# A change to a kernel

A Trainium2 kernel in raw Bass. Each change is traced through the code before it is run; then its result is given, and at the end why.

## The inputs

From the reference program:

~~~python
kernel_name = 'mk_xattn_ffn_d1_seqx_r4_1ac5d1'
~~~

The reference program's inputs, by name, type and shape:

~~~text
x: float32 [8, 256, 512]
ctx_2048: float32 [8, 256, 512]
_lenS2: int32 [8]
L0_xattn_w_q: float32 [512, 512]
L0_xattn_b_q: float32 [512]
L0_xattn_w_k: float32 [512, 512]
L0_xattn_b_k: float32 [512]
L0_xattn_w_v: float32 [512, 512]
L0_xattn_b_v: float32 [512]
L0_xattn_w_k_img: float32 [512, 512]
L0_xattn_b_k_img: float32 [512]
L0_xattn_w_v_img: float32 [512, 512]
L0_xattn_b_v_img: float32 [512]
L0_xattn_w_o: float32 [512, 512]
L0_xattn_b_o: float32 [512]
L0_xattn_g_q: float32 [512]
L0_xattn_g_k: float32 [512]
L0_xattn_g_k_img: float32 [512]
L0_ffn_router_weight: float32 [8, 512]
L0_ffn_router_bias: float32 [8]
L0_ffn_gate_up_proj: float32 [8, 512, 1024]
L0_ffn_gate_up_proj_bias: float32 [8, 1024]
L0_ffn_down_proj: float32 [8, 512, 512]
L0_ffn_down_proj_bias: float32 [8, 512]
~~~

## The kernel

This version passes the check below. Parts that the changes do not touch are left out, as marked.

~~~python
from contextlib import ExitStack
import numpy as np
import concourse.bass as bass
from concourse import mybir
F32 = mybir.dt.float32
F32R = mybir.dt.float32r
BF16 = mybir.dt.bfloat16
U32 = mybir.dt.uint32
I32 = mybir.dt.int32
ALU = mybir.AluOpType
ACT = mybir.ActivationFunctionType
AX = mybir.AxisListType.X
B = 8
S = 256
D = 512
NH = 16
# ... lines 17 to 20 left out
LN_EPS = 1e-5
# ... lines 22 to 24 left out
LIMIT = 7.0
NT = 23
ER = 2048
RW = 520
SKIP = 4096
TR = NE * ER // 128
GW = 2048
DW = 2056
def program(nc, x, ctxT, wqkvo, bias, bd3, rwT, wga, wgb, wd, cst, cm, out):
# ... lines 34 to 38 left out
    with ExitStack() as top:
# ... lines 40 to 48 left out
        def pe(fn, *waits):
            return op("tensor", fn, *waits)
        def dve(fn, *waits):
            return op("vector", fn, *waits)
        def act(fn, *waits):
            return op("scalar", fn, *waits)
        def pool(fn, *waits):
            return op("gpsimd", fn, *waits)
        def dma(eng, key, fn, *waits):
            if key not in dsem:
                dsem[key] = top.enter_context(nc.semaphore(f"d_{key}"))
# ... lines 60 to 63 left out
        def load(key, dst, src, *waits, eng="sync"):
            return dma(eng, key, lambda e: e.dma_start(dst, src), *waits)
        def sb(ctx, name, shape, dt=F32):
            return ctx.enter_context(nc.sbuf_tensor(name, shape, dt))
        bank = [top.enter_context(nc.psum_tensor(f"bank{i}", [128, 512], F32)) for i in range(8)]
        free = [[] for _ in range(8)]
        ident = sb(top, "ident", [128, 128])
# ... lines 71 to 75 left out
        half = sb(top, "half", [128, 2])
# ... lines 77 to 81 left out
        t_rw = load("rw", rw[:], rwT)
# ... lines 83 to 102 left out
        def mm3(o, lh, ll, rh, rl):
            def emit(e):
                n = len(lh)
                last = None
                for c in range(n):
                    for j, (a, b) in enumerate(((lh[c], rh[c]), (lh[c], rl[c]), (ll[c], rh[c]))):
                        last = nc.tensor.matmul(o, a, b, start=(c == 0 and j == 0), stop=(c == n - 1 and j == 2))
                return last
            return emit
        def transposes(o, src, n, np_=128, w=128):
            def emit(e):
                for k in range(n):
                    last = nc.tensor.transpose(o[:, k * np_:(k + 1) * np_], src[:, k * w:(k + 1) * w],
# ... lines 116 to 118 left out
        def split_psum(hi, lo, src, ready, *waits):
            th = act(lambda e: e.activation(hi, src, ACT.Copy), ready, *waits)
            tl = dve(lambda e: e.tensor_tensor(lo, src, hi.bitcast(F32), ALU.subtract), th)
# ... lines 122 to 131 left out
        with ExitStack() as ctx:
            WH = [sb(ctx, f"wh{i}", [128, C * D], F32R) for i in range(3)] + [whi3]
# ... lines 134 to 163 left out
            def load_batch(b):
                p = b % 2
                x_in[b] = load(f"x{p}", xt[p][:], x[b * S:(b + 1) * S, :].rearrange("(t p) d -> p t d", p=128), x_free[p])
                c_in[b] = load(f"c{p}", cr[p][:], ctxT[b], *c_free[p])
# ... lines 168 to 170 left out
            def load_w(i, p, *waits):
                return load(f"w{p}", wraw[p][:], wqkvo[i], *waits)
            def split_w(i, p, ready):
                th = act(lambda e: e.activation(WH[i][:], wraw[p][:], ACT.Copy), ready)
                tl = dve(lambda e: e.tensor_tensor(WL[i][:], wraw[p][:], WH[i][:].bitcast(F32), ALU.subtract), th)
# ... lines 176 to 193 left out
            def layer_norm(b):
                p = b % 2
                for t in range(2):
                    s_ = dve(lambda e, t=t: e.bn_stats(st6[:, t, :], xt[p][:, t, :]), x_in[b], ln_free[0])
                for t in range(2):
                    a_ = dve(lambda e, t=t: e.bn_aggr(mv[:, t, :], st6[:, t, :]), s_)
                v_ = dve(lambda e: e.tensor_scalar(ve[:], mv[:, :, 1], LN_EPS, None, ALU.add), a_)
                r_ = pool(lambda e: e.tensor_tensor(rs[:], ve[:], half[:], ALU.pow), v_, t_half)
                for t in range(2):
                    n_ = dve(lambda e, t=t: e.tensor_scalar(hn[t][:], xt[p][:, t, :], mv[:, t, 0:1], rs[:, t:t + 1],
                                                            ALU.subtract, ALU.mult), r_, hn_free[t])
                    ln_t[(b, t)] = n_
                ln_free[0] = n_
                x_free[p] = n_
            ln_free = [None]
            ln_t = {}
            def ln_transposes(b):
                p = b % 2
                for t in range(2):
# ... lines 213 to 216 left out
                    th, tl = split_psum(hth[p][:, :, t * 128:(t + 1) * 128], htl[p][:, :, t * 128:(t + 1) * 128],
# ... lines 218 to 220 left out
            def ctx_split(b):
                p = b % 2
                th = act(lambda e: e.activation(cth[p][:], cr[p][:], ACT.Copy), c_in[b], ct_free[p])
                tl = dve(lambda e: e.tensor_tensor(ctl[p][:], cr[p][:], cth[p][:].bitcast(F32), ALU.subtract), th)
# ... lines 225 to 235 left out
            def bd_split():
                th = act(lambda e: e.activation(bdh[:], bdr[:], ACT.Copy), t_bd)
                tl = dve(lambda e: e.tensor_tensor(bdl[:], bdr[:], bdh[:].bitcast(F32), ALU.subtract), th)
                tm = dve(lambda e: e.tensor_scalar(bdl[:], bdl[:], ML, None, ALU.mult), tl, t_cm)
                return dve(lambda e: e.scalar_tensor_tensor(out=bds[:], in0=bdh[:].bitcast(F32), scalar=MH, in1=bdl[:],
                                                            op0=ALU.mult, op1=ALU.add), tm)
# ... lines 242 to 245 left out
            def project(b, kind, t):
# ... lines 247 to 259 left out
                g = pe(mm3(bank[k][:], lh, ll, rh, rl), *ready, *w_t[kind], *free[k])
                if kind == 2:
                    a = dve(lambda e: e.tensor_tensor(vt[p][:, t * D:(t + 1) * D], bank[k][:], bi[2][:], ALU.add),
                            g, b_in, vt_free[p])
                    free[k] = [a]
# ... lines 265 to 267 left out
                a = dve(lambda e: e.tensor_tensor(pf[u][:], bank[k][:], bi[kind][:], ALU.add), g, b_in, pf_free[u])
                free[k] = [a]
                s_ = act(lambda e: e.activation(sqj[:], pf[u][:], ACT.Square, accum_out=ss[u][:]), a)
                m_ = dve(lambda e: e.tensor_scalar(ss[u][:], ss[u][:], 1.0 / D, RMS_EPS, ALU.mult, ALU.add), s_)
                r_ = pool(lambda e: e.tensor_tensor(sr[u][:], ss[u][:], half[:, 0:1], ALU.pow), m_, t_half)
                return g, (u, r_)
            def normalise(kind, u, r_):
                return dve(lambda e: e.scalar_tensor_tensor(out=pf[u][:], in0=pf[u][:], scalar=sr[u][:, 0:1],
                                                            in1=bi[3 + kind][:], op0=ALU.mult, op1=ALU.mult), r_)
            def to_heads(b, kind, t, u, n_):
                k = tbank()
                g = pe(transposes(bank[k], pf[u], 4), n_, *free[k])
                pf_free[u] = g
                src = bank[k][:].rearrange("p (c n) -> p c n", c=4)
                th, tl = split_psum(qth[kind][:, :, t * 128:(t + 1) * 128], qtl[kind][:, :, t * 128:(t + 1) * 128],
                                    src, g, qt_free[kind])
                free[k] = [th, tl]
                return th, tl
            def store_heads(b, kind, th, tl):
                dst = (qs if kind == 0 else ks)[b]
                for n, (tile, tok) in enumerate(((qth[kind], th), (qtl[kind], tl))):
                    for h4 in range(4):
                        o = dst[n].rearrange("d (h m) -> d h m", h=4)[:, h4, :]
                        i = tile[32 * h4:32 * h4 + 32, :, :].bitcast(F32).rearrange("p c n -> p (c n)")
                        z = load(f"s{kind}", o, i, tok)
                qt_free[kind] = z
# ... lines 294 to 304 stand in the diff
                gq, q1 = project(b, 0, 1)
                ht_free[p] = gq
# ... lines 307 to 309 left out
                if b + 1 < B:
                    ln_transposes(b + 1)
                gv, vv = project(b, 2, 1)
                ct_free[p] = gv
                vt_free[p] = v_out[b] = load(f"v{p}", vs[b], vt[p][:], vv)
                nk1 = normalise(1, *k1)
                store_heads(b, 0, *to_heads(b, 0, 1, q1[0], nq1))
# ... lines 317 to 324 stand in the diff
            over_a = [(done[n], count[n]) for n in ("tensor", "vector", "scalar", "gpsimd")] + \
                     [(dsem[k], dcount[k]) for k in ("s0", "s1", "v0", "v1")]
        with ExitStack() as ctx:
            qst = [sb(ctx, f"qst{i}", [128, NH, S], F32R) for i in range(3)]
# ... lines 329 to 335 stand in the diff
            oh_ = [sb(ctx, f"oh{i}", [128, C, S], F32R) for i in range(2)]
            ol_ = [sb(ctx, f"ol{i}", [128, C, S], F32R) for i in range(1)]
            xb = [sb(ctx, f"xb{i}", [128, D]) for i in range(2)]
            hr = [sb(ctx, f"hr{i}", [128, RW]) for i in range(2)]
            h2t = sb(ctx, "h2t", [128, 512])
            st6B = sb(ctx, "st6b", [128, 6])
# ... lines 342 to 347 stand in the diff
            ixf = sb(ctx, "ixf", [128, 2, 8])
            oht = sb(ctx, "oht", [128, 2, 2, NE])
# ... lines 350 to 355 left out
            M = sb(ctx, "M", [128, 2, NE], BF16)
# ... lines 357 to 363 left out
            st_in = {}
            st_free = [over_a, over_a, over_a]
            v_in = {}
            one_t = []
            for i in range(3):
                one_t.append(dve(lambda e, i=i: e.memset(kst[i][96:97, :, :].bitcast(F32), 1.0), *(over_a if i == 0 else ())))
            def load_stacks(b):
                i = b % 3
                w = list(st_free[i])
                for n, (dst, src, tok, part) in enumerate(((qst, qs, q_out, (0, 0, 1)), (kst, ks, k_out, (0, 1, 0)))):
                    for quad, plane in enumerate(part):
                        st_in[b] = load(f"st{i}", dst[i][32 * quad:32 * quad + 32, :, :].bitcast(F32)
                                        .rearrange("p h n -> p (h n)"), src[b][plane], tok[b], *w)
                v_in[b] = load(f"vb{i}", vb[i][:], vs[b], v_out[b], *w)
            mx_t = {}
            nm_t = {}
            m_in = {}
            mx_free = [over_a, over_a]
            def head(b, cb, h4):
                return h4 * 4 + cb
            def score_max(b, n):
                cb, h4 = divmod(n, 4)
                s_ = head(b, cb, h4)
                i = b % 3
                k = n % 2
                def emit(e):
                    for t in range(2):
                        last = nc.tensor.matmul(bank[k][:, t * 256:(t + 1) * 256],
                                                qst[i][0:96, s_, t * 128:(t + 1) * 128], kst[i][0:96, s_, :],
# ... lines 393 to 419 stand in the diff
            def probs(b, n):
                cb, h4 = divmod(n, 4)
                s_ = head(b, cb, h4)
                i = b % 3
                k = 2 + n % 2
                u = pn[0] % 6
                pn[0] += 1
                def emit(e):
                    for t in range(2):
                        last = nc.tensor.matmul(bank[k][:, t * 256:(t + 1) * 256],
# ... lines 430 to 436 stand in the diff
                return g
            o_t = {}
# ... lines 439 to 441 left out
            def values(b, g4):
                k = 4 + gn[0] % 2
                f = gn[0] % 2
                gn[0] += 1
                us = [pt_t[(b, 4 * g4 + j)] for j in range(4)]
                def emit(e):
                    for half_ in range(2):
                        for t in range(2):
                            for j in range(4):
                                lhs = onef[:] if half_ else vb[b % 3][:, t * D + g4 * 128 + 32 * j:t * D + g4 * 128 + 32 * j + 32]
                                last = nc.tensor.matmul(bank[k][32 * j:32 * j + 32, half_ * 256:half_ * 256 + 256], lhs,
                                                        pt[us[j][0]][:, t * 256:(t + 1) * 256],
                                                        start=(t == 0), stop=(t == 1))
                    return last
                g = pe(emit, *[u[1] for u in us], v_in[b], t_onef, *free[k])
                for u in us:
                    pt_free[u[0]] = g
                r_ = dve(lambda e: e.reciprocal(rec[0][:], bank[k][:, 256:512]), g)
                m_ = dve(lambda e: e.tensor_tensor(of[f][:], bank[k][:, 0:256], rec[0][:], ALU.mult), r_, of_free[f])
                free[k] = [m_]
                h_ = act(lambda e: e.activation(oh_[b % 2][:, g4, :], of[f][:], ACT.Copy), m_, o_free[b % 2])
                l_ = pool(lambda e: e.tensor_tensor(ol_[0][:, g4, :], of[f][:], oh_[b % 2][:, g4, :].bitcast(F32),
                                                    ALU.subtract), h_, o_free[(b + 1) % 2])
                of_free[f] = l_
                o_t[b] = (h_, l_)
                return g
            xb_free = [None, None]
            xb_in = {}
            hr_free = [None, None]
# ... lines 471 to 475 left out
            def load_x(b):
                for t in range(2):
# ... lines 478 to 484 stand in the diff
                rl = [wlo3[:, c * D:(c + 1) * D] for c in range(C)]
                g = pe(mm3(bank[k][:], lh, ll, rh, rl), *o_t[b], *w_t[3], *free[k])
                if t == 1:
                    o_free[b % 2] = g
                p_ = pool(lambda e: e.tensor_tensor(xb[t][:], xb[t][:], bo[:], ALU.add), xb_in[(b, t)], b_in)
                a_ = dve(lambda e: e.tensor_tensor(xb[t][:], bank[k][:], xb[t][:], ALU.add), g, p_)
                free[k] = [a_]
# ... lines 492 to 524 stand in the diff
                for t in range(2):
                    m_ = dve(lambda e, t=t: e.max(m8[:, t, :], lg[:, t, :]), c_)
                d_ = dve(lambda e: e.tensor_tensor(dd[:], m8[:, :, 1], m8[:, :, 0], ALU.subtract), m_)
                e_ = act(lambda e: e.activation(ee[:], dd[:], ACT.Exp), d_)
                for t in range(2):
                    i_ = dve(lambda e, t=t: e.max_index(ix[:, t, :], m8[:, t, :], lg[:, t, :]), m_)
                f_ = dve(lambda e: e.tensor_copy(ixf[:], ix[:]), i_)
                o_ = dve(lambda e: e.tensor_tensor(oht[:], IOTA, ixf[:, :, 0:2].unsqueeze(3).to_broadcast([128, 2, 2, NE]),
                                                   ALU.is_equal), f_)
                M_ = dve(lambda e: e.tensor_tensor(M[:], oht[:, :, 0, :], oht[:, :, 1, :], ALU.add), o_, rk[0])
                s_ = dve(lambda e: e.tensor_scalar(se[:], ee[:], 1.0, None, ALU.add), e_)
                w_ = dve(lambda e: e.reciprocal(wa[:], se[:]), s_)
                w2_ = dve(lambda e: e.tensor_tensor(wb[:], ee[:], wa[:], ALU.mult), w_)
                for t in range(2):
                    a_ = dve(lambda e, t=t: e.tensor_scalar(tmp8[:, t, :], oht[:, t, 0, :], wa[:, t:t + 1], None, ALU.mult), w_)
                for t in range(2):
                    y_ = dve(lambda e, t=t: e.scalar_tensor_tensor(out=hr[t][:, 512:520], in0=oht[:, t, 1, :],
                                                                   scalar=wb[:, t:t + 1], in1=tmp8[:, t, :],
                                                                   op0=ALU.mult, op1=ALU.add), a_, w2_, *([hr_free[t]]))
                for t in range(2):
                    z_ = dve(lambda e, t=t: e.tensor_copy(sc3[:, t, 0, :].bitcast(F32R), hr[t][:, 512:520]), y_, s3_free[0])
                for t in range(2):
                    z1 = dve(lambda e, t=t: e.tensor_copy(sc3[:, t, 1, :], sc3[:, t, 0, :]), z_)
                    z2 = dve(lambda e, t=t: e.tensor_tensor(sc3[:, t, 2, :], hr[t][:, 512:520], sc3[:, t, 0, :], ALU.subtract), z_)
                return M_, y_, z2
# ... lines 550 to 556 stand in the diff
                    nc.tensor.matmul(r[:, 8:16], tri[:], M[:, 1, :], start=True, stop=False)
                    nc.tensor.matmul(r[:, 8:16], ones[:], M[:, 0, :], start=False, stop=True)
                    nc.tensor.matmul(r[:, 16:24], ones[:], M[:, 0, :], start=True, stop=False)
                    return nc.tensor.matmul(r[:, 16:24], ones[:], M[:, 1, :], start=False, stop=True)
                g = pe(emit, M_, t_tri, t_ones, *free[k])
                rk[0] = g
                p_ = dve(lambda e: e.tensor_tensor(pos[:], bank[k][:, 0:16].rearrange("p (t e) -> p t e", t=2),
                                                   run[:].unsqueeze(1).to_broadcast([128, 2, NE]), ALU.add), g, t_run, run_t[0])
                n_ = dve(lambda e: e.tensor_tensor(run[:], bank[k][:, 16:24], run[:], ALU.add), p_)
                run_t[0] = n_
                free[k] = [n_]
                q_ = dve(lambda e: e.tensor_tensor(pr[:], oht[:], pos[:].unsqueeze(2).to_broadcast([128, 2, 2, NE]), ALU.mult), p_)
                r_ = dve(lambda e: e.tensor_reduce(sl[:], pr[:].rearrange("p t j e -> p (t j) e"), AX, ALU.add), q_)
                i_ = dve(lambda e: e.tensor_copy(si[b % 2][:], sl[:]), r_, si_free[b % 2])
                for t in range(2):
                    for j in range(2):
                        n = 2 * t + j
                        z = dma("gpsimd", f"sc{b % 2}", lambda e, n=n, t=t: e.indirect_dma_start(
                            slot, bass.IndirectOffsetOnAxis(ap=si[b % 2][:, n:n + 1], axis=0),
                            TOK[:, 2 * b + t:2 * b + t + 1], None), i_, t_slot)
                    hr_free[t] = load(f"hr{t}", hb[b * S + t * 128:b * S + (t + 1) * 128, :], hr[t][:], y_)
# ... lines 578 to 584 stand in the diff
                                                   sc3[:, t, :, :].rearrange("p a e -> p (a e)"), ident[:])
                    return last
                g = pe(emit, z2, *free[k])
                s3_free[0] = g
# ... lines 589 to 595 stand in the diff
                    free[k] = [d_]
                    xb_free[t] = d_
                    ob_free[t] = load(f"ob{t}", out[b * S + t * 128:b * S + (t + 1) * 128, :], ob[t][:], d_)
                s3t_free[0] = g
                base_out.append(ob_free[0])
                base_out.append(ob_free[1])
# ... lines 602 to 639 stand in the diff
        with ExitStack() as ctx:
            raw = [sb(ctx, f"raw{i}", [128, DW]) for i in range(3)]
            wh = [sb(ctx, f"eh{i}", [128, 3, GW], F32R) for i in range(2)]
            wl = [sb(ctx, f"el{i}", [128, 3, GW], F32R) for i in range(2)]
            gb = [sb(ctx, f"gb{i}", [128, 8]) for i in range(2)]
# ... lines 645 to 647 left out
            ga = [sb(ctx, f"ga{i}", [128, S]) for i in range(2)]
            up = [sb(ctx, f"up{i}", [128, S]) for i in range(2)]
# ... lines 650 to 658 left out
            tab = sb(ctx, "tab", [2 * NT, 128])
            ids = sb(ctx, "ids", [128, 2 * NT])
            ti = sb(ctx, "ti", [128, 2 * NT], U32)
# ... lines 662 to 667 left out
            b8 = sb(ctx, "b8", [128, NT, NE])
            Ei = sb(ctx, "Ei", [128, NT])
            ohE = sb(ctx, "ohE", [128, NT, NE])
            e0 = sb(ctx, "e0", [128, 1])
            pd = sb(ctx, "pd", [128, NT])
            gx = sb(ctx, "gx", [128, 2 * NT], U32)
            wx = sb(ctx, "wx", [128, NT], U32)
            ba = sb(ctx, "ba", [128, NT])
            def bc(ap, n):
                return ap.unsqueeze(2).to_broadcast([128, NT, n])
            def ch(fn, *w):
                last[0] = dve(fn, last[0], *w)
                return last[0]
            last = [run_t[0]]
            ch(lambda e: e.tensor_tensor(cn[:], run[:], EBASE, ALU.subtract), *over_b)
            ch(lambda e: e.tensor_scalar(ci[:], cn[:], 255.0, None, ALU.add))
            ch(lambda e: e.tensor_scalar(cj[:], ci[:], 8, None, ALU.logical_shift_right))
            ch(lambda e: e.tensor_copy(nt[:], cj[:]))
            ch(lambda e: e.tensor_tensor_scan(en[:], onef[:, 0:NE], nt[:], 0.0, ALU.mult, ALU.add), t_onef)
            ch(lambda e: e.tensor_tensor(sn[:], en[:], nt[:], ALU.subtract))
            ch(lambda e: e.tensor_tensor(b8[:], TI8, en[:].unsqueeze(1).to_broadcast([128, NT, NE]), ALU.is_ge))
            ch(lambda e: e.tensor_reduce(Ei[:], b8[:], AX, ALU.add))
            ch(lambda e: e.tensor_tensor(ohE[:], IT8, bc(Ei[:], NE), ALU.is_equal))
            ch(lambda e: e.tensor_scalar(gj[:], en[:], SPT, None, ALU.is_le))
            ch(lambda e: e.tensor_reduce(gk[:, 0:1], gj[:], AX, ALU.add))
            ch(lambda e: e.tensor_scalar(gj[:], IO8, gk[:, 0:1], None, ALU.is_equal))
            ch(lambda e: e.tensor_tensor(gj[:], gj[:], sn[:], ALU.mult))
            ch(lambda e: e.tensor_reduce(gk[:, 1:2], gj[:], AX, ALU.add))
            ch(lambda e: e.tensor_scalar(gk[:, 2:3], gk[:, 0:1], float(ER // 128), SPR, ALU.mult, ALU.add))
            ch(lambda e: e.scalar_tensor_tensor(out=gk[:, 3:4], in0=gk[:, 1:2], scalar=-2.0, in1=gk[:, 2:3],
                                                op0=ALU.mult, op1=ALU.add))
            ch(lambda e: e.tensor_scalar(gk[:, 2:3], gk[:, 3:4], float(TR), None, ALU.min))
            t_gi = ch(lambda e: e.tensor_copy(gi[:], gk[:, 2:3]))
            t_tab = dma("gpsimd", "tab", lambda e: e.indirect_dma_start(
                tab[:], None, slot.rearrange("(a n) o -> a (n o)", n=128),
                bass.IndirectOffsetOnAxis(ap=gi[0:2 * NT, :], axis=0)), t_gi, *over_b)
            ch(lambda e: e.tensor_scalar(e0[:], Ei[:, 0:1], -float(NE), None, ALU.add))
            ch(lambda e: e.tensor_scalar(pd[:], Ei[:], float(NE), e0[:, 0:1], ALU.is_equal, ALU.mult))
            ch(lambda e: e.tensor_tensor(Ei[:], Ei[:], pd[:], ALU.add))
            ch(lambda e: e.tensor_tensor(ohE[:], IT8, bc(Ei[:], NE), ALU.is_equal))
            ch(lambda e: e.tensor_scalar(ba[:], Ei[:], 128.0, PIDX, ALU.mult, ALU.add))
            t_wx = ch(lambda e: e.tensor_copy(wx[:], ba[:]))
            g_ids = pe(lambda e: nc.tensor.transpose(bank[0][:, 0:2 * NT], tab[:], ident[0:2 * NT, 0:2 * NT]), t_tab, *free[0])
            ch(lambda e: e.tensor_copy(ids[:], bank[0][:, 0:2 * NT]), g_ids)
            free[0] = [last[0]]
            t_ti = ch(lambda e: e.tensor_copy(ti[:], ids[:]))
# ... lines 714 to 720 stand in the diff
            w_ok = {}
            rn = [0]
# ... lines 723 to 730 left out
            def fetch_w(i, part):
                src = (wga, wgb, wd)[part]
                n = GW if part < 2 else DW
                z = gather(f"raw{part}", raw[part][:, 0:n], src, wx[:, i:i + 1], t_wx, *(raw_free[part] or ()),
                           *(over_b if i == 0 else ()))
                w_in[(i, part)] = z
            w_in = {}
# ... lines 738 to 749 stand in the diff
            x_ok = {}
            xh_free = [None, None]
            ww_free = [None, None]
            ww_t = {}
            def turn_x(i):
                p = i % 2
                for r in range(2):
                    k = 4 + r
                    g = pe(transposes(bank[k], xs[p][:, r, :], 4), xs_in[i], *free[k])
                    th, tl = split_psum(xh[p][:, :, r * 128:(r + 1) * 128], xl[p][:, :, r * 128:(r + 1) * 128],
                                        bank[k][:].rearrange("p (c n) -> p c n", c=4), g, xh_free[p])
                    free[k] = [th, tl]
                a_ = dve(lambda e: e.tensor_tensor(pw[:], xs[p][:, :, 512:520],
                                                   ohE[:, i, :].unsqueeze(1).to_broadcast([128, 2, NE]), ALU.mult), xs_in[i])
                ww_t[i] = dve(lambda e: e.tensor_reduce(ww[p][:], pw[:], AX, ALU.add), a_, ww_free[p])
                xs_free[p] = [g, a_]
                x_ok[i] = (th, tl)
# ... lines 767 to 769 left out
            up_free = [None, None]
            sg_free = [None, None]
            mn = [0]
            def gate_up(i, m):
# ... lines 774 to 778 left out
                def emit(e):
                    for h in range(2):
                        o = bank[k][:, h * 256:(h + 1) * 256]
                        for c in range(C):
                            off = (c % 2) * 1024 + h * 512 + m * 128
                            lh = wh[p][:, c // 2, off:off + 128]
# ... lines 785 to 787 left out
                            last_ = nc.tensor.matmul(o, ll, xh[p][:, c, :], start=False, stop=(c == C - 1))
                    return last_
# ... lines 790 to 805 stand in the diff
                ga_free[q] = z_
                up_free[q] = z_
                sg_free[q] = l_
                a_ok[i] = (h_, l_)
            ys_free = [None, None]
            add_t = [None]
            def down(i, r):
                p = i % 2
                k = 6 + r
                lh = [ah[p][:, c, r * 128:(r + 1) * 128] for c in range(C)]
                ll = [al[p][:, c, r * 128:(r + 1) * 128] for c in range(C)]
                rh = [wh[p][:, 2, c * D:(c + 1) * D] for c in range(C)]
                rl = [wl[p][:, 2, c * D:(c + 1) * D] for c in range(C)]
                g = pe(mm3(bank[k][:], lh, ll, rh, rl), *a_ok[i], *w_ok[(i, 2)], *free[k])
# ... lines 820 to 826 stand in the diff
            def add_rows(i, toks):
                p = i % 2
                prev = add_t[0]
                for r in range(2):
                    z = dma("gpsimd", f"add{p}", lambda e, r=r: e.indirect_dma_start(
                        out, bass.IndirectOffsetOnAxis(ap=ti[:, 2 * i + r:2 * i + r + 1], axis=0), ys[r][:], None,
                        bounds_check=T - 1, oob_is_err=False, compute_op=ALU.add), toks[r], t_ti, *(prev or base_out))
                for r in range(2):
                    ys_free[r] = z
                add_t[0] = [z]
            fetch_x(0)
            for part in range(3):
                fetch_w(0, part)
            fetch_x(1)
            for part in range(3):
                split_expert(0, part)
            turn_x(0)
            for part in range(3):
                fetch_w(1, part)
# ... lines 846 to 860 stand in the diff
                            fetch_x(i + 2)
                        split_expert(i + 1, 1)
                        if i + 2 < NT:
                            fetch_w(i + 2, 1)
                    gate_up(i, 2)
                    if i + 1 < NT:
                        split_expert(i + 1, 2)
                        if i + 2 < NT:
# ... lines 869 to 872 left out
        def drive(name):
            def body(e):
                seen = {}
                for fn, waits, sem, n in queues[name]:
                    for s, v in waits:
                        if seen.get(id(s), 0) < v:
# ... lines 879 to 888 left out
def constants():
# ... lines 890 to 901 left out
    i = np.arange(NT)
    cm[:, 136:136 + 8 * NT] = np.repeat(i, 8)
    cm[:, 320:320 + 8 * NT] = np.tile(np.arange(8), NT)
# ... lines 905 to 940 left out
~~~

## The check

Each version is built for the chip and then run in the instruction-level simulator with its race detector on. The run must end, and the outputs must be finite and agree with the reference within bounds. A version can fail by a data race, a semaphore race, a deadlock, NaN or inf, wrong values, a read of memory that it has not written, or a refusal by the build. The simulator fills memory that was never written with NaN and refuses most reads of bytes that still belong to an earlier tile. The race detector takes semaphore waits and drains, with what follows from them, as order. Queue order serves between TensorE's matmuls and transposes, except in the row-tile case below; on another engine it does not order a compute instruction's write after an earlier compute instruction's read, whatever the distance. It also counts as data races, when nothing orders them, two engines on one PSUM bank and 32-partition quadrant, reads included; two matmuls from different row tiles of one tiling mode into one bank and quadrant; and two Pool instructions in which different Q7 cores both read or both write the same 16 partitions, the cores being counted from each operand's start partition. A wait on an engine's compute instruction covers its earlier compute instructions. Most reads of SBUF or PSUM bytes last written under another tensor's name are refused, padding included.

## Change 1, to the kernel above

~~~diff
--- before.py
+++ after.py
@@ -294,11 +294,13 @@
                 (q_out if kind == 0 else k_out)[b] = z
             for b in range(B):
                 p = b % 2
-                if b + 1 < B:
-                    layer_norm(b + 1)
+                if 0 < b and b + 1 < B:
+                    load_batch(b + 1)
                 _, q0 = project(b, 0, 0)
                 _, k0 = project(b, 1, 0)
                 nq0 = normalise(0, *q0)
+                if b + 1 < B:
+                    layer_norm(b + 1)
                 _, _ = project(b, 2, 0)
                 nk0 = normalise(1, *k0)
                 to_heads(b, 0, 0, q0[0], nq0)
@@ -317,8 +319,6 @@
                 if b + 1 < B:
                     ctx_split(b + 1)
                 store_heads(b, 1, *to_heads(b, 1, 1, k1[0], nk1))
-                if b + 2 < B:
-                    load_batch(b + 2)
                 if b == 0:
                     later[0]()
                     t_bds = bd_split()
@@ -329,7 +329,7 @@
             kst = [sb(ctx, f"kst{i}", [128, NH, S], F32R) for i in range(3)]
             vb = [sb(ctx, f"vb{i}", [128, 2 * D]) for i in range(3)]
             mx = [sb(ctx, f"mx{i}", [128, 2, NH]) for i in range(2)]
-            nm = [sb(ctx, f"nm{i}", [NH, 2, 128]) for i in range(2)]
+            nm = [sb(ctx, f"nm{i}", [8, 2, 128]) for i in range(2)]
             pt = [sb(ctx, f"pt{i}", [128, 512]) for i in range(6)]
             rec = [sb(ctx, f"rec{i}", [128, S]) for i in range(1)]
             of = [sb(ctx, f"of{i}", [128, S]) for i in range(2)]
@@ -342,6 +342,8 @@
             mvB = sb(ctx, "mvb", [128, 2])
             veB = sb(ctx, "veb", [128, 1])
             rsB = sb(ctx, "rsb", [128, 1])
+            nmB = sb(ctx, "nmb", [128, 1])
+            nm_free = [None]
             lg = sb(ctx, "lg", [128, 2, NE])
             m8 = sb(ctx, "m8", [128, 2, 8])
             ix = sb(ctx, "ix", [128, 2, 8], U32)
@@ -393,27 +395,27 @@
                                                 start=True, stop=True)
                     return last
                 g = pe(emit, st_in[b], *free[k])
-                d_ = dve(lambda e: e.tensor_reduce(mx[b % 2][:, :, s_], bank[k][:].rearrange("p (t n) -> p t n", t=2),
+                d_ = dve(lambda e: e.tensor_reduce(mx[b % 2][:, :, n], bank[k][:].rearrange("p (t n) -> p t n", t=2),
                                                    AX, ALU.max), g, *mx_free[b % 2])
                 free[k] = [d_]
-                mx_t[b] = d_
-            def send_max(b):
-                k = ubank()
+                mx_t[(b, n // 8)] = d_
+            def send_max(b, half_):
+                k = 7
                 def emit(e):
                     for t in range(2):
-                        last = nc.tensor.transpose(bank[k][0:NH, t * 128:(t + 1) * 128], mx[b % 2][:, t, :], ident[:])
+                        last = nc.tensor.transpose(bank[k][0:8, t * 128:(t + 1) * 128],
+                                                   mx[b % 2][:, t, 8 * half_:8 * half_ + 8], ident[:])
                     return last
-                g = pe(emit, mx_t[b], *free[k])
-                mx_free[b % 2] = [g]
-                a_ = act(lambda e: e.activation(nm[b % 2][:].rearrange("h t n -> h (t n)"), bank[k][0:NH, 0:256],
-                                                ACT.Copy, scale=-1.0), g, m_in.get(b - 2))
+                g = pe(emit, mx_t[(b, half_)], *free[k])
+                if half_:
+                    mx_free[b % 2] = [g]
+                a_ = act(lambda e: e.activation(nm[half_][:].rearrange("h t n -> h (t n)"), bank[k][0:8, 0:256],
+                                                ACT.Copy, scale=-1.0), g, m_in.get((b - 1, half_)))
                 free[k] = [a_]
-                m_in[b] = load(f"m{b % 2}", qst[b % 3][96:97, :, :].bitcast(F32),
-                               nm[b % 2][:].rearrange("h t n -> h (t n)"), a_)
-            ub = [0]
-            def ubank():
-                ub[0] += 1
-                return 6 + (ub[0] - 1) % 2
+                row = qst[b % 3][96:97, :, :].bitcast(F32).rearrange("p (h c) n -> p c h n", c=4)
+                for j in range(2):
+                    m_in[(b, half_)] = load(f"m{half_}", row[:, 2 * half_ + j, :, :],
+                                            nm[half_][4 * j:4 * j + 4, :, :].rearrange("h t n -> h (t n)"), a_)
             pt_free = [None] * 6
             pt_t = {}
             pn = [0]
@@ -430,7 +432,7 @@
                                                 kst[i][0:97, s_, t * 128:(t + 1) * 128], qst[i][0:97, s_, :],
                                                 start=True, stop=True)
                     return last
-                g = pe(emit, st_in[b], m_in[b], one_t[2], *free[k])
+                g = pe(emit, st_in[b], m_in[(b, n // 8)], one_t[2], *free[k])
                 a_ = act(lambda e: e.activation(pt[u][:], bank[k][:], ACT.Exp, scale=SCALE), g, pt_free[u])
                 free[k] = [a_]
                 pt_t[(b, n)] = (u, a_)
@@ -478,7 +480,7 @@
                     xb_in[(b, t)] = load(f"xb{t}", xb[t][:], x[b * S + t * 128:b * S + (t + 1) * 128, :], xb_free[t],
                                          *(over_a if b == 0 else ()))
             def out_project(b, t):
-                k = ubank()
+                k = 6 + t
                 lh = [oh_[b % 2][:, c, t * 128:(t + 1) * 128] for c in range(C)]
                 ll = [ol_[0][:, c, t * 128:(t + 1) * 128] for c in range(C)]
                 rh = [whi3[:, c * D:(c + 1) * D] for c in range(C)]
@@ -492,33 +494,37 @@
                 s_ = dve(lambda e: e.bn_stats(st6B[:], xb[t][:]), a_)
                 s_ = dve(lambda e: e.bn_aggr(mvB[:], st6B[:]), s_)
                 v_ = dve(lambda e: e.tensor_scalar(veB[:], mvB[:, 1:2], LN_EPS, None, ALU.add), s_)
-                r_ = pool(lambda e: e.tensor_tensor(rsB[:], veB[:], half[:, 0:1], ALU.pow), v_)
-                h_ = dve(lambda e: e.tensor_scalar(hr[t][:, 0:512], xb[t][:], mvB[:, 0:1], rsB[:, 0:1],
-                                                   ALU.subtract, ALU.mult), r_, hr_free[t])
+                r_ = pool(lambda e: e.tensor_tensor(rsB[:], veB[:], half[:, 0:1], ALU.pow), v_, nm_free[0])
+                n_ = dve(lambda e: e.tensor_scalar(nmB[:], mvB[:, 0:1], rsB[:, 0:1], -1.0, ALU.mult, ALU.mult), r_, nm_free[0])
+                h_ = act(lambda e: e.activation(hr[t][:, 0:512], xb[t][:], ACT.Identity, scale=rsB[:, 0:1],
+                                                bias=nmB[:, 0:1]), n_, hr_free[t])
+                nm_free[0] = h_
                 x2_t[(b, t)] = a_
                 h2_t[(b, t)] = h_
             h2t_free = [None]
-            def router(b, t):
-                k = ubank()
+            def router_turn(b, t):
+                k = 7
                 g = pe(transposes(bank[k], hr[t], 4), h2_t[(b, t)], *free[k])
                 a_ = act(lambda e: e.activation(h2t[:], bank[k][:], ACT.Copy), g, h2t_free[0])
                 free[k] = [a_]
-                k2 = lgb[0]
+                h2t_t[0] = a_
+            h2t_t = [None]
+            def router(b, t):
+                k = 6
                 def emit(e):
                     for c in range(C):
-                        last = nc.tensor.matmul(bank[k2][:, t * 8:t * 8 + 8], h2t[:, c * 128:(c + 1) * 128],
+                        last = nc.tensor.matmul(bank[k][:, t * 8:t * 8 + 8], h2t[:, c * 128:(c + 1) * 128],
                                                 rw[:, c * NE:(c + 1) * NE], start=(c == 0), stop=(c == C - 1))
                     return last
-                g = pe(emit, a_, t_rw, *free[k2])
+                g = pe(emit, h2t_t[0], t_rw, *free[k])
                 h2t_free[0] = g
-                free[k2] = [g]
+                free[k] = [g]
                 lg_t[(b, t)] = g
-            lgb = [0]
             rk = [None]
             si_free = [None, None]
             pass
             def choose(b):
-                k2 = lgb[0]
+                k2 = 6
                 c_ = dve(lambda e: e.tensor_tensor(lg[:].rearrange("p t e -> p (t e)"), bank[k2][:, 0:16], RB, ALU.add),
                          lg_t[(b, 0)], lg_t[(b, 1)])
                 free[k2] = [c_]
@@ -550,7 +556,7 @@
             s3_free = [None]
             s3t_free = [None]
             def rank(b, M_, y_, z2):
-                k = ubank()
+                k = 7
                 def emit(e):
                     r = bank[k]
                     nc.tensor.matmul(r[:, 0:8], tri[:], M[:, 0, :], start=True, stop=True)
@@ -578,7 +584,7 @@
                 si_free[b % 2] = z
             run_t = [None]
             def add_bias(b, z2):
-                k = ubank()
+                k = 6
                 def emit(e):
                     for t in range(2):
                         last = nc.tensor.transpose(bank[k][0:24, t * 128:(t + 1) * 128],
@@ -589,7 +595,7 @@
                 a_ = act(lambda e: e.activation(s3t[:], bank[k][0:24, 0:256], ACT.Copy), g, s3t_free[0])
                 free[k] = [a_]
                 for t in range(2):
-                    k = ubank()
+                    k = 7 - t
                     g = pe(lambda e, t=t, k=k: nc.tensor.matmul(bank[k][:], s3t[:, t * 128:(t + 1) * 128], bds[:],
                                                                 start=True, stop=True), a_, t_bds, *free[k])
                     d_ = dve(lambda e, t=t, k=k: e.tensor_tensor(ob[t][:], bank[k][:], xb[t][:], ALU.add), g, ob_free[t])
@@ -602,38 +608,44 @@
             load_stacks(0)
             load_x(0)
             load_stacks(1)
-            hold = {}
+            load_stacks(2)
             for step in range(-1, B + 1):
                 bB, bC, bD = step + 1, step, step - 1
                 for n in range(NH):
                     if bB < B:
                         score_max(bB, n)
+                        if n == 9:
+                            send_max(bB, 0)
                     if 0 <= bC < B:
-                        gp = probs(bC, n)
-                        if n >= 5 and n % 4 == 1:
-                            values(bC, n // 4 - 1)
-                    if 0 <= bD < B:
-                        if n == 2:
+                        probs(bC, n)
+                        if n == 1:
+                            send_max(bC, 1)
+                    if 0 <= bD:
+                        if n == 1:
+                            gv = values(bD, 3)
+                            if bD + 3 < B:
+                                st_free[bD % 3] = [gv]
+                                load_stacks(bD + 3)
+                        elif n == 4:
                             out_project(bD, 0)
-                        if n == 3:
+                        elif n == 5:
                             out_project(bD, 1)
-                if 0 <= bC < B:
-                    gv = values(bC, 3)
-                    st_free[bC % 3] = [gv]
-                if bB < B:
-                    send_max(bB)
-                if 0 <= bD < B:
-                    router(bD, 0)
-                    router(bD, 1)
-                    M_, y_, z2 = choose(bD)
-                    rank(bD, M_, y_, z2)
-                    add_bias(bD, z2)
-                    if bD + 1 < B:
-                        load_x(bD + 1)
-                if bC >= 0 and bC + 3 < B:
-                    load_stacks(bC + 3)
-                if step == -1:
-                    load_stacks(2)
+                        elif n == 7:
+                            router_turn(bD, 0)
+                        elif n == 8:
+                            router(bD, 0)
+                            router_turn(bD, 1)
+                        elif n == 10:
+                            router(bD, 1)
+                            M_, y_, z2 = choose(bD)
+                        elif n == 12:
+                            rank(bD, M_, y_, z2)
+                        elif n == 14:
+                            add_bias(bD, z2)
+                            if bD + 1 < B:
+                                load_x(bD + 1)
+                    if 0 <= bC < B and n >= 5 and n % 4 == 1:
+                        values(bC, n // 4 - 1)
             over_b = [(done[n], count[n]) for n in ("tensor", "vector", "scalar", "gpsimd")] + base_out[-2:] + \
                      [(dsem[k], dcount[k]) for k in ("sc0", "sc1", "hr0", "hr1")]
         wo_ctx.close()
@@ -714,7 +726,7 @@
             ch(lambda e: e.tensor_scalar(ids[:], ids[:], float(T - 1), None, ALU.min))
             t_gx = ch(lambda e: e.tensor_copy(gx[:], ids[:]))
             raw_free = [None] * 3
-            wh_free = [None, None]
+            wh_free = [[None] * 3, [None] * 3]
             gb_free = [None, None]
             xs_free = [[], []]
             xs_in = {}
@@ -738,12 +750,12 @@
             def split_expert(i, part):
                 p = i % 2
                 z = w_in[(i, part)]
-                th = act(lambda e: e.activation(wh[p][:, part, :], raw[part][:, 0:GW], ACT.Copy), z, wh_free[p])
+                th = act(lambda e: e.activation(wh[p][:, part, :], raw[part][:, 0:GW], ACT.Copy), z, wh_free[p][part])
                 tl = dve(lambda e: e.tensor_tensor(wl[p][:, part, :], raw[part][:, 0:GW], wh[p][:, part, :].bitcast(F32),
                                                    ALU.subtract), th)
                 toks = [th, tl]
                 if part == 2:
-                    tb = dve(lambda e: e.tensor_copy(gb[p][:], raw[2][:, GW:DW]), z, gb_free[p])
+                    tb = dve(lambda e: e.tensor_copy(gb[p][:], raw[2][:, GW:DW]), z, *(gb_free[p] or ()))
                     toks.append(tb)
                 raw_free[part] = toks
                 w_ok[(i, part)] = toks
@@ -790,16 +802,18 @@
                 g = pe(emit, *x_ok[i], *w_ok[(i, 0)], *w_ok[(i, 1)], *free[k])
                 if m == C - 1:
                     xh_free[p] = g
+                    wh_free[p][0] = wh_free[p][1] = g
                 tb = w_ok[(i, 2)][2]
                 g_ = dve(lambda e: e.tensor_scalar(ga[q][:], bank[k][:, 0:256], gb[p][:, m:m + 1], LIMIT, ALU.add, ALU.min),
                          g, tb, ga_free[q])
                 s_ = act(lambda e: e.activation(sg[q][:], ga[q][:], ACT.Sigmoid, scale=ALPHA), g_, sg_free[q])
-                u_ = dve(lambda e: e.tensor_scalar(up[q][:], bank[k][:, 256:512], gb[p][:, 4 + m:5 + m], LIMIT, ALU.add,
-                                                   ALU.min), up_free[q])
-                free[k] = [u_]
-                gb_free[p] = u_
-                v_ = dve(lambda e: e.tensor_scalar(up[q][:], up[q][:], -LIMIT, 1.0, ALU.max, ALU.add), u_)
-                y_ = dve(lambda e: e.tensor_tensor(up[q][:], up[q][:], ga[q][:], ALU.mult), v_)
+                u_ = act(lambda e: e.activation(up[q][:], bank[k][:, 256:512], ACT.Identity, bias=gb[p][:, 4 + m:5 + m]),
+                         g, tb, up_free[q])
+                free[k] = [u_, g_]
+                gb_free[p] = (u_, g_)
+                v_ = dve(lambda e: e.tensor_scalar(up[q][:], up[q][:], LIMIT, -LIMIT, ALU.min, ALU.max), u_)
+                y_ = dve(lambda e: e.scalar_tensor_tensor(out=up[q][:], in0=up[q][:], scalar=1.0, in1=ga[q][:],
+                                                          op0=ALU.add, op1=ALU.mult), v_, g_)
                 z_ = dve(lambda e: e.tensor_tensor(sg[q][:], up[q][:], sg[q][:], ALU.mult), y_, s_)
                 h_ = act(lambda e: e.activation(ah[p][:, m, :], sg[q][:], ACT.Copy), z_, a_free[p])
                 l_ = dve(lambda e: e.tensor_tensor(al[p][:, m, :], sg[q][:], ah[p][:, m, :].bitcast(F32), ALU.subtract), h_)
@@ -820,7 +834,7 @@
                 a_ = act(lambda e: e.activation(ys[r][:], bank[k][:], ACT.Copy, scale=ww[p][:, r:r + 1]), g, ww_t[i], ys_free[r])
                 free[k] = [a_]
                 if r == 1:
-                    wh_free[p] = g
+                    wh_free[p][2] = g
                     a_free[p] = g
                     ww_free[p] = a_
                 return a_
@@ -846,15 +860,15 @@
             for i in range(NT + 1):
                 if i < NT:
                     gate_up(i, 0)
-                if i > 0:
-                    toks = [down(i - 1, 0), down(i - 1, 1)]
-                    add_rows(i - 1, toks)
-                if i < NT:
                     if i + 1 < NT:
                         split_expert(i + 1, 0)
                         if i + 2 < NT:
                             fetch_w(i + 2, 0)
                     gate_up(i, 1)
+                if i > 0:
+                    toks = [down(i - 1, 0), down(i - 1, 1)]
+                    add_rows(i - 1, toks)
+                if i < NT:
                     if i + 1 < NT:
                         turn_x(i + 1)
                         if i + 2 < NT:
~~~

### Trace

1. The hunks, in order.
 - Phase A loop: `load_batch(b + 1)` moves to the head of trip b (for b ≥ 1); `layer_norm(b + 1)` moves after `nq0`.
 - `nm`: [16,2,128] becomes [8,2,128]; new `nmB` [128,1] and `nm_free`.
 - `mx` is indexed by n; `send_max` is split in halves on bank 7; `m_in` is keyed (b, half).
 - `probs` waits on `m_in[(b, n // 8)]`.
 - `out_project` uses bank 6+t; LN2's final step moves to ACT; `router` is split, with banks 7 and 6; `choose` uses bank 6, `rank` 7, `add_bias` 6 then 7−t.
 - The phase B schedule is interleaved.
 - Phase C: `wh_free` per part, `gb_free` a tuple, `up` made on ACT, `down` after `gate_up(i, 1)`.

2. Phase A loads. `load_batch(b + 1)` waits on `x_free[p]` and `c_free[p]`. Formerly trip b ended with `load_batch(b + 2)`; now trip b+1 starts with it, so the sequence is the same and batches 2..7 load at b = 1..6. Batches 0 and 1 come from unprinted lines, as before. At b = 1, `load_batch(2)` waits on `x_free[0]`, last set by `layer_norm(0)`, and precedes `layer_norm(2)` in that trip. `ctx_split(b + 1)` at trip b follows the load of b+1. The buffer held batch b−1, split in trip b−2. Closed.

3. `layer_norm(b + 1)` after `normalise(0)`. `ln_transposes(b + 1)` still follows later and waits on `ln_t`. `hn_free[t]` was set by `ln_transposes(b)` in trip b−1. `ve` and `rs` are guarded by `ln_free[0]` on the first DVE operation, which is DVE's own last `n_`. The first write of `ve` by DVE comes after that wait, and the Pool read of the old `ve` precedes `n_` through `r_`. Nothing between touches these names. Closed.

4. Score maxima. At n, `d_` writes `mx[b % 2][:, :, n]` and records `mx_t[(b, n // 8)]`. `send_max(bB, 0)` comes at n = 9, after columns 0..7. The PE wait on column 7's DVE token covers the earlier columns. PE reads columns 0..7 while DVE writes columns 8+: different bytes, strided in free bytes. `send_max(bC, 1)` at n = 1 of the next step reads columns 8..15. By then `score_max(bC + 1, 0..1)` writes the other `mx`. `mx_free[b % 2]` is set to g at half 1, before batch b+2 writes. The g of half 1 is a later PE instruction than half 0's, so it covers both. Closed.

5. Row order: n = 4·cb + h4 and s_ = 4·h4 + cb. Half 0 holds cb 0,1; row r of `nm` is n = 8·half + r. `rearrange("p (h c) n -> p c h n", c=4)` gives head = 4h + c; `row[:, 2*half_ + j]` is c = cb, over h, taking `nm` rows 4j..4j+3, which are h4 = 0..3. The match holds. The shapes: destination [1,4,256], source [4,256] after the rearrange to "h (t n)". The element counts agree at 1024, but the shapes differ by a leading 1. Does `dma_start` accept that? The former pair was [1,16,256] against [16,256], the same form, in code that builds. The destination runs of 256 elements are contiguous in n, and dim 0 has one partition.

6. The two loads of a half share key `m{half_}`; `m_in` keeps the later token. With both counted on one semaphore, a wait for the total after both needs both full 16s. Next-batch loads on that key come only after ACT's `a_` with `m_in.get((b - 1, half_))`, so nothing extra is in flight when that count is awaited. `probs` n<8 waits for m0 only; the first user is at step bC, n = 0, after `send_max(bC, 0)` at the previous step. `probs(bC, 8)` needs `m_in[(bC,1)]`, sent at n = 1. Both keys exist in code order.

7. Does the WAR on row 96 hold? `qst[b % 3]` row 96 was last read by `probs(b − 3, ·)`. `send_max(b, 0)` loads into it at step b−1, n = 9; its load waits on `a_`, which waits on g, which waits on `mx_t[(b,0)]`. Those scores waited on `st_in[b]`, which waited on `st_free = [gv]` of `values(b−3, 3)`, a PE instruction after all probs of b−3. Ordered. The probs of half 0 read only heads with cb 0,1, while half 1 writes cb 2,3: distinct free bytes of row 96. The score matmuls read rows 0:96 only. For the first trips, `load_stacks` waits on `over_a` and writes quads 0..2; row 96 is written by the m loads only. Closed.

8. `nm[half_]` WAR: ACT's write waits on the previous batch's DMA for that half. `over_a` for the first ACT write passes through g, `mx_t` and `mx_free` = `over_a`. Alignment: the ACT output starts at partition 0, bank rows 0:8. `ident[:]` is a 128×128 fp32 operand with `mx` [128,8] as data: output [8,128]. Legal.

9. Banks 6 and 7 in code order within a step: n=1 `send_max` (7), n=4 `out_project` 0 (6), n=5 `out_project` 1 (7), n=7 turn (7), n=8 router (6), turn (7), n=9 `send_max` (7), n=10 router (6), `choose` (6), 12 rank (7), 14 `add_bias` 6, 7, 6. In n=9, score_max's send comes before n=10. Each but `router` sets `free[k]` to its reader. `router(b,0)` sets `free[6] = [g]`, a PE token; the previous reader was `a_` of `out_project(b,0)`, which g waited on. `router(b,1)` writes columns 8:16 with its own start flag: clearing bits leaves the finished columns 0:8 data intact. `choose` waits on both.

10. Is anything missing between router(b,0) and other bank 6 users? None but `router(b,1)` and `choose` lie at n = 8..10. `add_bias` at n = 14 waits on `free[6]` = `choose`'s `c_`. The loop reads transposes on `free[k]`; t=0 uses bank 7 after rank's `n_`, which follows `p_`. t=1 uses bank 6 after ACT's `a_`. Good.

11. `rank` leaves columns 16:24 with start clearing bits: unchanged code. Its accumulations are sequential groups. Fine.

12. LN2 on ACT. `rsB` by Pool waits on `nm_free[0]` = ACT's read. `nmB` = mean·rs·(−1): DVE `tensor_scalar` with a [P,1] scalar and an immediate. ACT waits on `n_`, which covers `r_` transitively, and on `a_`'s xb write through DVE. `veB` rewrite against the earlier Pool read: DVE wrote `n_` after `r_`; was that order in effect? DVE waited `r_` at `n_`, so yes. `mvB` is read by `nmB` and rewritten by the next `bn_aggr`, both on DVE; the wait there is `s_` of bn_stats, a later DVE instruction, and a wait covers earlier ones. The `veB` write waits on `s_`. `st6B`: bn_stats waits on `a_`, a later DVE instruction. `nmB` rewritten after `nm_free[0]`. Closed.

13. hr WAR: `hr_free[t]` is the store of hr after `y_`; ACT waits on it. The store, however, waits only on `y_`. Does `y_` cover ACT's `h_`? `y_` follows `choose`'s `c_`, which waits on `lg_t`, PE after the transposes waiting on `h2_t`. Covered. The PE transposes' read of `hr[:,0:512]` against the next ACT write: ACT's `a_` (h2t copy) waited g earlier on the same queue. Covered. Reading `xb` on ACT: the next write is `load_x(b+1)` after `xb_free`, the DVE `d_`, downstream of `h_`.

14. ACT now waits on DVE `n_` at n = 4 and 5. Cycles? `values(bD, 3)` at n = 1 needs `pt_t[(bD, 12..15)]`, issued in the previous step. `pt` has 6 slots: at step bC, probs 0 and 1 come before `values(bD,3)` in code. Slots: 16 per batch; the four pending 12..15 of bD plus 0,1 make six.

15. Do probs(bC, 0), (bC, 1) take slots still owned? The previous values group (8..11) was issued at n = 13, before those; u of probs(bC,0) was used six earlier, n = 10 of bD, freed by `values(bD, 2)` at n = 13. n = 1 uses n = 11's. At n = 2 the slot of 12 is freed by `values(bD,3)` at n = 1. Later: `values(bC,0)` at n = 5, after probs 5; slots 0..5 fill six; n = 6 reuses 0. Closed, no cycle.

16. `o_free`/`ol_`: single `ol_`. `values(bC,0)` at n = 5 is issued after `out_project(bD,1)` at n = 5 by code order, since the values line stands last. It waits `o_free[(b+1)%2]`, set by that `out_project`. `out_project` reads `o_t[bD]` from `values(bD,3)`; at step bD values of bC have not yet overwritten anything. `o_t[*]` h_, l_ cover earlier groups. At step 8, bC = 8 is out, `bD = 7` runs. Good.

17. `load_stacks(bD + 3)` at n = 1: `score_max(bB = bD+2)` uses a stack other than bD+3. `load_stacks(2)` is now up front, with `over_a`. `vb[b%3]` is last read by `gv`. `one_t` writes kst row 96 only once. `over_a` lists only s0,s1,v0,v1 and engine counts, with the phase A loads consumed. No change.

18. Phase C. `gate_up(i, m==3)` sets `wh_free[p][0]` and `[1]`. `split_expert(i+1, part)` writes `wh[(i+1)%2]`, last read by i−1: parts 0,1 by `gate_up(i−1,3)`, part 2 by `down(i−1)`. `down(i−1)` now comes after `gate_up(i,1)`, before `split_expert(i+1,2)` which follows `gate_up(i,2)`. Good. `wl` on DVE waits on `th`, which carries it.

19. `turn_x(i+1)` follows `down(i−1)`: `ww_free` set. `ww[p]` of i+1 shares i−1's buffer; order kept. `ah`: `gate_up(i)` writes the other p; `a_free` covers i−2.

20. `up`: ACT `u_` waits g, tb, `up_free`. `bias` is an SBUF [128,1] operand. `g_` on DVE and `u_` on ACT both read bank k, the same bank and quadrants. What orders them?

21. `u_` waits on g, tb, `up_free[q]`, not on `g_`. On ACT the preceding `s_` waits on `g_`: `act(... Sigmoid ..., g_, sg_free[q])`. Waits sit on the in-order ACT queue before `s_`, so `u_` cannot begin until `g_` has completed. That orders the two bank readers. `u_` touches no `s_` output.

22. `gb_free` tuple is splatted with `or ()`. (`u_`,`g_`) of m = 3 cover earlier ones. `v_` clamps to ±7 and `y_` = (up+1)·ga; formerly min, max, +1: equal. `z_` likewise, and `up_free` = `z_` covers DVE reads; `free[k]` lists both readers.

23. Forecast: no fault was found in the printed lines. The riskiest access is ACT's read of bank k beside DVE's; it is closed by the Sigmoid's wait on `g_`. Next is the split row 96 DMA, closed by the head map of step 5. The version is expected to pass.

Verdict before the run: it passes the check (chance of passing: 80 in 100).

### Result

The version passed the check.

## Why change 1 passed

A near version failed with a data race:

~~~text
RaceCondition: Single-core race (core 0)
WRITE(ol0) without proper synchronization with prior op READ(ol0) which is PE instruction #991, but this WRITE is only synchronized with PE instructions through #988.
Prior Instruction I-1190 :  PE Matmult out=[dt.float32@bank7_set:[[512, 128], [1, 512]]] in=[dt.float32r@wohi_set:[[2048, 128], [1, 512]], dt.float32r@ol0_set+128:[[1024, 128], [1, 128]]] start_tensor_calc=False stop_tensor_calc=False tile_size=(128, 128) tile_position=(0, 0) 
[cut]
~~~

From that version to this one:

~~~diff
--- before.py
+++ after.py
@@ -621,6 +621,4 @@
                         if n == 1:
                             send_max(bC, 1)
-                        if n >= 5 and n % 4 == 1:
-                            values(bC, n // 4 - 1)
                     if 0 <= bD:
                         if n == 1:
@@ -647,4 +645,6 @@
                             if bD + 1 < B:
                                 load_x(bD + 1)
+                    if 0 <= bC < B and n >= 5 and n % 4 == 1:
+                        values(bC, n // 4 - 1)
             over_b = [(done[n], count[n]) for n in ("tensor", "vector", "scalar", "gpsimd")] + base_out[-2:] + \
                      [(dsem[k], dcount[k]) for k in ("sc0", "sc1", "hr0", "hr1")]
~~~

The tightest place is `ol_`, a single buffer shared by all batches. `values(bC, 0)` has Pool write `ol_[0][:, 0, :]`, waiting on `o_free[(b + 1) % 2]`. For b = bC that is the slot of bD = bC − 1, which `out_project(bD, 1)` fills: `if t == 1: o_free[b % 2] = g`. The token is read when the code issues the wait, so `out_project(bD, 1)` must be issued first.

Both calls fall at n = 5. In this version the line `if 0 <= bC < B and n >= 5 and n % 4 == 1:` stands after the bD block, so the wait names the new token. In the near version `values` stood before it, and the wait took an older token or None.

The message fits: the read of `ol0_set+128` into `bank7` is t = 1 of `out_project` (`k = 6 + t`), PE #991, and the write is ordered only through #988. The writer is not named; it is likely the subtract `l_` of `values(bC, 0)`. Before the change, `out_project` ran at n = 2 and 3, ahead of the first `values` at n = 5. The deciding rule comes from the code: a wait names only the token stored when it is issued.

On a chip. No chip run of this version is shown, and a pass in the simulator leaves that open.

The trace in hindsight. Step 16 decided it: it placed `values(bC,0)` after `out_project(bD,1)` at n = 5 and tied that to `o_free[(b+1)%2]`, the place where the near version broke.

One false step. Step 2 says "the sequence is the same". At b = 0 the old code issued `load_batch(2)` before `later[0]()` and `bd_split()`; now it comes after both, at the head of trip 1. That is harmless here.

Step 23 ranked ACT's read of bank k as riskiest; the near run points at `ol_`, which it does not name. Step 2 rested partly on the left-out first loads, and step 3 on the left-out setter of `hn_free`. The pass settles the builder doubt in step 5 about [1,4,256] against [4,256].

To carry over. When calls are interleaved in a new schedule and a wait reads its token from a Python variable, check that the call which sets the token is issued earlier, especially for a single buffer shared by consecutive batches.
